# A change to a kernel

A Trainium2 kernel in raw Bass. Each change is traced through the code before it is run; then its result is given, and at the end why.

## The inputs

From the reference program:

~~~python
kernel_name = 'mk_flamingo_gated_d2_seqx_r4_6a0ac6'
~~~

The reference program's inputs, by name, type and shape:

~~~text
x: float32 [8, 512, 256]
ctx_1024: float32 [8, 512, 256]
mask_Bx1xS2_if1: int32 [8, 1, 512]
g_xattn: float32 [2]
g_ffn: float32 [2]
L0_xattn_wq: float32 [256, 256]
L0_xattn_bq: float32 [256]
L0_xattn_wk: float32 [256, 256]
L0_xattn_bk: float32 [256]
L0_xattn_wv: float32 [256, 256]
L0_xattn_bv: float32 [256]
L0_xattn_wo: float32 [256, 256]
L0_xattn_bo: float32 [256]
L0_ffn_wg: float32 [256, 8]
L0_ffn_fc1_w: float32 [8, 1024, 256]
L0_ffn_fc1_b: float32 [8, 1024]
L0_ffn_fc2_w: float32 [8, 1024, 256]
L0_ffn_fc2_b: float32 [8, 256]
L0_ffn_ln_gamma: float32 [256]
L0_ffn_ln_beta: float32 [256]
L1_xattn_q_map: float32 [256, 256]
L1_xattn_k_map: float32 [256, 256]
L1_xattn_v_map: float32 [256, 256]
L1_xattn_output_map: float32 [256, 256]
L1_ffn_weight: float32 [256, 256]
L1_ffn_bias: float32 [256]
~~~

## The kernel

This version passes the check below. Parts that the changes do not touch are left out, as marked.

~~~python
from contextlib import ExitStack
import concourse.bass as bass
from concourse import mybir
F32 = mybir.dt.float32
BF16 = mybir.dt.bfloat16
F32R = mybir.dt.float32r
I32 = mybir.dt.int32
ACT = mybir.ActivationFunctionType
ALU = mybir.AluOpType
AX = mybir.AxisListType
ds = bass.ds
P = 128
B, SEQ, D = 8, 512, 256
TPB = SEQ // P
NT = B * TPB
N = B * SEQ
KD = D // P
H, DH = 16, 16
G, HG = 4, 4
E, FF = 8, 1024
KF = FF // P
CAP = 2 * int(1.25 * ((N + E - 1) // E))
ZROWS = E * CAP // (P * B)
CHUNK = 256
NCH = CAP // CHUNK
VW = DH + 1
TERM_ROWS = 3 * DH
MASK_ROWS = TERM_ROWS + 2
ROWS = MASK_ROWS + 2
HALF = P // 2
# ... lines 31 to 56 left out
        self.sem, self.k = sem, 0
# ... lines 58 to 60 left out
def build(nc, a, out, stop=99):
    ctx = ExitStack()
    with ctx:
        S = Shared()
        S.nc, S.a, S.out, S.w = nc, a, out, {}
        S.sem = lambda name: ctx.enter_context(nc.semaphore(name))
        S.stage_sems, S.sems_ctx = [], ExitStack()
        def sb(name, shape, dt=F32):
            return ctx.enter_context(nc.sbuf_tensor(name, shape, dt))
        def dram(name, shape, dt=F32):
            return nc.dram_tensor(name, shape, dt).ap()
        ctx.enter_context(nc.allow_non_contiguous_dma(reason="small vectors, head-wise rows"))
        S.X = sb("X", [P, NT, D])
        S.BIG = sb("BIG", [P, NT, D])
        S.ident = sb("ident", [P, P])
        S.identb = sb("identb", [P, P], BF16)
        S.onesb = sb("onesb", [P, P], BF16)
        S.triu = sb("triu", [P, P], BF16)
        S.rank8 = sb("rank8", [P, E])
        S.half = sb("half", [P, TPB])
        S.tg = sb("tg", [P, 4])
        for w in ("wq0", "wk0", "wv0", "wo0", "wq1", "wk1", "wv1", "wo1"):
            S.w[w] = sb(w, [P, KD, D])
        S.w["wg"] = sb("wg", [P, KD, E])
        S.w["bq"] = sb("bq", [P, KD])
        S.w["bk"] = sb("bk", [P, KD])
        for w in ("bv_b", "bo_b", "gamma_b", "beta_b", "fb_b"):
            S.w[w] = sb(w, [P, D])
        S.b1T = sb("b1T", [P, E * KF])
        S.idx = sb("idx", [P, 2, NT])
        S.gate = sb("gate", [P, 2, NT])
        S.logit = sb("logit", [P, NT, E])
        S.onehot = sb("onehot", [P, 2 * E, NT], BF16)
        S.row_put = sb("row_put", [P, 2, NT], I32)
        S.row_get = sb("row_get", [P, 2, NT], I32)
        S.amax = sb("amax", [P, B])
        S.wrscale = sb("wrscale", [P, 1])
        S.qs = [dram(f"qs{l}", (H, 2, DH, N)) for l in range(2)]
# ... lines 99 to 105 stand in the diff
        S.ybuf = dram("ybuf", (E * CAP + P, D))
        stages = [setup, project, lambda S: attention(S, 0), route, place, experts, combine,
                  lambda S: attention(S, 1), merge, quantise]
        for n, stage in enumerate(stages):
# ... lines 110 to 112 left out
def scope(S, n):
    ctx = ExitStack()
    nc = S.nc
    return (ctx, lambda name, shape, dt=F32: ctx.enter_context(nc.sbuf_tensor(f"{n}_{name}", shape, dt)),
            lambda name, shape, dt=F32: ctx.enter_context(nc.psum_tensor(f"{n}_{name}", shape, dt)),
            lambda name, keep=False: S.sem(f"{n}_{name}") if keep else stage_sem(S, f"{n}_{name}"))
# ... lines 119 to 122 left out
    for sem in S.stage_sems:
        e.sem_clear(sem)
    S.stage_sems = []
def setup(S):
    nc, a = S.nc, S.a
    ctx, sb, ps, sem = scope(S, "s")
    with ctx:
        raw = [sb(f"raw{j}", [P, KD, D]) for j in range(4)]
        b1raw = sb("b1raw", [E * KF, P])
        mi = sb("mi", [B, SEQ], I32)
        mf = sb("mf", [B, 2, SEQ])
        mparts = sb("mparts", [B, 2, SEQ], F32R)
        mzero = sb("mzero", [B, 2, SEQ], F32R)
        mone = sb("mone", [B, 2, SEQ], F32R)
        gl = sb("gl", [P, 4])
        pw = [ps(f"pw{j}", [P, KD, KD, P]) for j in range(4)]
        pb = ps("pb", [P, E * KF])
        S.ld_c, S.ld_x = sem("ld_c"), sem("ld_x")
        ld_raw, ld, ld_mask, ld_g = sem("ld_raw"), sem("ld"), sem("ld_mask"), sem("ld_g")
        id0, idd, tr, ev, vc, st = sem("id0"), sem("idd"), sem("tr"), sem("ev"), sem("vc"), sem("st")
        with nc.Block() as block:
            @block.sync
            def _(e):
                for j, w in enumerate(("L0_xattn_wq", "L0_xattn_wk", "L0_xattn_wv", "L0_xattn_wo")):
                    e.dma_start(raw[j][:, :, :], a[w].rearrange("(t p) c -> p t c", p=P)).then_inc(ld_raw, 16)
                e.dma_start(b1raw[:, :], a["L0_ffn_fc1_b"].rearrange("e (j p) -> (e j) p", p=P)).then_inc(ld_raw, 16)
# ... lines 149 to 155 stand in the diff
                               ("wv1", "L1_xattn_v_map"), ("wo1", "L1_xattn_output_map"), ("wg", "L0_ffn_wg")):
                    e.dma_start(S.w[w][:, :, :], a[src].rearrange("(k p) o -> p k o", p=P)).then_inc(ld, 16)
                    n += 1
                for w, src in (("bq", "L0_xattn_bq"), ("bk", "L0_xattn_bk")):
                    e.dma_start(S.w[w][:, :], a[src].rearrange("(k p) -> p k", p=P)).then_inc(ld, 16)
                    n += 1
                for w, src in (("bv_b", "L0_xattn_bv"), ("bo_b", "L0_xattn_bo"), ("gamma_b", "L0_ffn_ln_gamma"),
                               ("beta_b", "L0_ffn_ln_beta"), ("fb_b", "L1_ffn_bias")):
# ... lines 164 to 169 stand in the diff
                    e.dma_start(S.extra[l][2:4, :].rearrange("s (b t) -> b s t", b=B), mone[:, :, :].bitcast(F32)).then_inc(st, 16)
                if past(16 * n):
                    e.wait_ge(ld, 16 * n)
                e.wait_ge(st, 64)
            @block.gpsimd
            def _(e):
                e.memset(S.ident[:, :], 0.0).then_inc(id0, 1)
                e.memset(S.onesb[:, :], 1.0).then_inc(id0, 1)
                e.memset(S.half[:, :], -0.5).then_inc(idd, 1)
                e.wait_ge(id0, 2)
                e.affine_select(out=S.ident[:, :], in_=S.ident[:, :], compare_op=ALU.not_equal, fill=1.0,
                                base=0, pattern=[[-1, P]], channel_multiplier=1).then_inc(idd, 1)
                e.affine_select(out=S.triu[:, :], in_=S.onesb[:, :], compare_op=ALU.is_ge, fill=0.0,
                                base=0, pattern=[[1, P]], channel_multiplier=-1).then_inc(idd, 1)
                e.iota(S.rank8[:, :], pattern=[[-1, E]], base=E, channel_multiplier=0,
                       allow_small_or_imprecise_dtypes=True).then_inc(idd, 1)
            @block.tensor
            def _(e):
                e.wait_ge(idd, 4)
                e.wait_ge(ld_raw, 80)
                for j in range(4):
                    for k in range(KD):
                        for t in range(KD):
                            e.transpose(pw[j][:, k, t, :], raw[j][:, t, k * P:(k + 1) * P], S.ident[:, :]).then_inc(tr, 1)
                e.transpose(pb[:, :], b1raw[:, :], S.ident[0:E * KF, 0:E * KF]).then_inc(tr, 1)
            @block.scalar
            def _(e):
                e.wait_ge(ld_g, 32)
                e.activation(S.tg[:, :], gl[:, :], ACT.Tanh).then_inc(ev, 1)
                for j, w in enumerate(("wq0", "wk0", "wv0", "wo0")):
                    if past(4 * j + 4):
                        e.wait_ge(tr, 4 * j + 4)
                    e.activation(S.w[w][:, :, :], pw[j][:, :, :, :], ACT.Copy, scale=0.25 if w == "wq0" else 1.0).then_inc(ev, 1)
                e.wait_ge(tr, 17)
                e.activation(S.b1T[:, :], pb[:, :], ACT.Copy).then_inc(ev, 1)
            @block.vector
            def _(e):
# ... lines 207 to 210 left out
                e.tensor_scalar(mf[:, 0, :], mi[:, :], 0.0, -1.0, ALU.not_equal, ALU.add).then_inc(c.up(), 1)
                e.wait_ge(c.sem, c.k)
                e.tensor_scalar(mf[:, 1, :], mf[:, 0, :], 1.0e9, None, ALU.mult).then_inc(c.up(), 1)
                e.wait_ge(c.sem, c.k)
                e.tensor_copy(mparts[:, 0, :], mf[:, 1, :]).then_inc(c.up(), 1)
                e.wait_ge(c.sem, c.k)
# ... lines 217 to 226 stand in the diff
    def __init__(self, S, sb, sem, n="", sets=2):
        self.S, self.sets = S, sets
        self.stats6 = sb(f"stats{n}", [P, TPB, 6])
# ... lines 230 to 250 left out
    def apply(self, e, b, j, src, dst):
# ... lines 252 to 255 left out
        for t in range(TPB):
            e.tensor_scalar(dst[:, t, :], src[:, t, :], self.mv[j][:, t, 0:1], self.rstd[j][:, t:t + 1],
                            ALU.subtract, ALU.mult).then_inc(self.normed, 1)
# ... lines 259 to 261 left out
def store_parts(e, dst, b, parts, count):
    hpt = P // DH
    for s in range(2):
        for t in range(KD):
            e.dma_start(dst[t * hpt:(t + 1) * hpt, s, :, ds(b * SEQ, SEQ)], parts[s][:, t, :].bitcast(F32)).then_inc(count, 16)
def project(S):
# ... lines 268 to 278 stand in the diff
        jobs = ("k0", "k1", "q0")
        order = ("k0", "v0", "k1", "v1", "q0")
        full = {j: sb(f"full_{j}", [P, KD, SEQ]) for j in jobs}
# ... lines 282 to 288 stand in the diff
        ev = {j: sem(f"ev_{j}") for j in order}
# ... lines 290 to 302 left out
        def evicted(e, j, b):
            m = b * len(order) + order.index(j) - 3
# ... lines 305 to 319 stand in the diff
            if j[0] == "v":
                l = int(j[1])
                e.wait_ge(ev[j], b + 1)
                e.dma_start(S.vs[l][ds(b * SEQ, SEQ), :].rearrange("(t p) c -> p t c", p=P),
                            va[l][:, :, :, :].rearrange("p t h c -> p t (h c)")).then_inc(kst[j], 16)
            else:
                e.wait_ge(cutl[j], b + 1)
                store_parts(e, dst[j], b, parts[j], kst[j])
# ... lines 328 to 337 stand in the diff
                for j in ("v0", "v1"):
                    e.wait_ge(kst[j], 16 * B)
                for j in jobs:
                    e.wait_ge(kst[j], 64 * B)
            @block.tensor
            def _(e):
# ... lines 344 to 352 left out
                def values(j, b, src):
                    evicted(e, j, b)
                    for t in range(TPB):
                        for k in range(KD):
                            for px, pw in PASSES:
                                last = e.matmul(tokens_bank(j, b)[:, t, :], src[px][:, k, t * P:(t + 1) * P], w[j][pw][:, k, :],
                                                start=(k == 0 and (px, pw) == PASSES[0]),
# ... lines 360 to 369 stand in the diff
                    turn(e, S, pT, hn).then_inc(turned, 1)
                turn_context(0)
                e.wait_ge(wlo, 5)
                for b in range(B):
# ... lines 374 to 381 left out
                    e.wait_ge(tpl, 2 * b + 2)
# ... lines 383 to 390 stand in the diff
                    if b:
                        e.wait_ge(kst["k1"], 64 * b)
                    e.tensor_tensor(parts["k1"][LO][:, :, :], full["k1"][:, :, :], parts["k1"][HI][:, :, :],
                                    ALU.subtract).then_inc(cutl["k1"], 1)
            @block.scalar
            def _(e):
                e.activation(bq4[:, :], S.w["bq"][:, :], ACT.Copy, scale=0.25).then_inc(one, 1)
                e.wait_ge(one, 2)
                for n, j in enumerate(raw):
                    e.activation(w[j][HI], raw[j][:, :, :], ACT.Copy).then_inc(whi, 1)
                def high_turned(m, dst, job):
                    b = m // 2
                    e.wait_ge(turned, m + 1)
                    if b:
                        e.wait_ge(pj[job], b)
                    e.activation(dst[HI][:, :, :], pT[:, :, :], ACT.Copy).then_inc(tph, 1)
# ... lines 407 to 412 left out
                for b in range(B):
# ... lines 414 to 423 left out
                    e.activation(va[1][:, :, :, 0:DH], tokens_bank("v1", b).rearrange("p t (h c) -> p t h c", h=H),
# ... lines 425 to 435 left out
            def _(e):
                e.memset(va[0][:, :, :, DH:VW], 1.0).then_inc(vc, 1)
                e.memset(va[1][:, :, :, DH:VW], 1.0).then_inc(vc, 1)
                e.wait_ge(vc, 2)
                e.memset(mb[:, :], 0.0).then_inc(one, 1)
                e.wait_ge(one, 2)
                def prepare(b):
# ... lines 443 to 449 stand in the diff
                    if b:
                        e.wait_ge(turned, 2 * b)
                    nb.apply(e, b, 0, S.X[:, ds(b * TPB, TPB), :], hn)
                def low_turned(m, dst):
                    e.wait_ge(tph, m + 1)
                    e.tensor_tensor(dst[LO][:, :, :], pT[:, :, :], dst[HI][:, :, :], ALU.subtract).then_inc(tpl, 1)
                def low(j, b):
                    e.wait_ge(cuth[j], b + 1)
                    e.tensor_tensor(parts[j][LO][:, :, :], full[j][:, :, :], parts[j][HI][:, :, :],
                                    ALU.subtract).then_inc(cutl[j], 1)
                prepare(0)
                apply(0)
                for n, j in enumerate(raw):
                    e.wait_ge(whi, n + 1)
                    e.tensor_tensor(w[j][LO], raw[j][:, :, :], w[j][HI], ALU.subtract).then_inc(wlo, 1)
                low_turned(0, cT)
                for b in range(B):
                    e.wait_ge(mke, b + 1)
# ... lines 468 to 470 left out
                    for t in range(KD):
                        e.scalar_tensor_tensor(out=full["k0"][:, t, :], in0=bank("k0", b)[:, t, :], scalar=S.w["bk"][:, t:t + 1],
                                               in1=mb[:, :], op0=ALU.add, op1=ALU.mult).then_inc(ev["k0"], 1)
# ... lines 474 to 486 left out
def out_rows(S, b, g):
    r, kd = (g % 2) * HALF, g // 2
    return S.BIG[r:r + HALF, b * TPB + kd * KD:b * TPB + (kd + 1) * KD, :].rearrange("p t d -> p (t d)")
def attended(S, b, k, t):
    return S.BIG[:, b * TPB + k * KD:b * TPB + (k + 1) * KD, :].rearrange("p t d -> p (t d)")[:, t * P:(t + 1) * P]
class Division:
    EARLY = B - 2
    def __init__(self, S, l):
        self.S, self.l, self.ctx = S, l, ExitStack()
        sb = lambda name, shape: self.ctx.enter_context(S.nc.sbuf_tensor(f"d{l}_{name}", shape, F32))
        self.den, self.rec = sb("den", [P, B * G, DH]), sb("rec", [P, B * G, DH])
# ... lines 498 to 502 left out
    def store(self, e, b):
        e.wait_ge(self.inverted, b + 1)
        for g in range(G):
            e.dma_start(self.S.dens[self.l][b, g % 2, :, g // 2, :].rearrange("h (x c) -> h x c", c=DH),
                        self.rec[:, b * G + g, :]).then_inc(self.put[b % 2], 16)
    def broadcast(self, e, b):
        e.wait_ge(self.put[b % 2], 16 * G * (b // 2 + 1))
        if b >= 2:
            e.wait_ge(self.scaled, b - 1)
        for x in range(2):
            rows = self.S.dens[self.l][b, x].rearrange("h (o k) t -> h o (k t)", o=1)
            e.dma_start(self.wide[b % 2][x * HALF:(x + 1) * HALF, :, :].rearrange("p k t -> p (k t)"),
                        rows.broadcast_to([HG, DH, KD * SEQ])).then_inc(self.spread[b % 2], 16)
    def scale(self, e, b):
        e.wait_ge(self.spread[b % 2], 32 * (b // 2 + 1))
        rows = self.S.BIG[:, tiles(b), :].rearrange("p (k t) d -> p k (t d)", k=KD)
        e.tensor_tensor(rows, rows, self.wide[b % 2][:, :, :], ALU.mult).then_inc(self.scaled, 1)
def attention(S, l):
    nc = S.nc
    S.division = division = Division(S, l)
    ctx, sb, ps, sem = scope(S, f"a{l}")
    U = 2 * TPB
    NG = B * G
# ... lines 526 to 532 stand in the diff
        k = [sb(f"k{j}", [P, 2, SEQ], F32R) for j in range(G)]
# ... lines 534 to 540 stand in the diff
        pout = [ps(f"pout{j}", [P, SEQ]) for j in range(2)]
# ... lines 542 to 553 stand in the diff
        def max_bank(m):
            return ring[(m if m < AHEAD else AHEAD + 2 * (m - AHEAD)) % 3]
        def score_bank(s):
# ... lines 557 to 562 stand in the diff
                    at = slice(b * SEQ, (b + 1) * SEQ)
                    for hh in range(2):
                        r, heads = HALF * hh, slice(g * HG + hh, (g + 1) * HG, 2)
                        e.dma_start(k[j][r:r + 2 * DH, :, :].bitcast(F32),
                                    S.ks[l][heads, 0:2, :, at].rearrange("h s d t -> (s d) h t")).then_inc(ld[j], 16)
                        e.dma_start(q[j][r + DH:r + 3 * DH, :, :].bitcast(F32),
                                    S.qs[l][heads, 0:2, :, at].rearrange("h s d t -> (s d) h t")).then_inc(ld[j], 16)
                        e.dma_start(k[j][r + 2 * DH:r + 3 * DH, :, :].bitcast(F32),
                                    S.ks[l][heads, 0, :, at].rearrange("h d t -> d h t")).then_inc(ld[j], 16)
                        e.dma_start(q[j][r:r + DH, :, :].bitcast(F32),
                                    S.qs[l][heads, 0, :, at].rearrange("h d t -> d h t")).then_inc(ld[j], 16)
                        e.dma_start(k[j][r + TERM_ROWS:r + MASK_ROWS, :, :].bitcast(F32),
                                    S.extra[l][0:2, at].rearrange("s (o t) -> s o t", o=1).broadcast_to([2, 2, SEQ])
                                    ).then_inc(ld[j], 16)
                def load_ones(j):
                    ones = S.extra[l][2:4, 0:2 * SEQ].rearrange("s (o t) -> s o t", o=2)
                    for hh in range(2):
                        r = HALF * hh
                        e.dma_start(q[j][r + TERM_ROWS:r + MASK_ROWS, :, :].bitcast(F32), ones).then_inc(ld_ones, 16)
                        e.dma_start(k[j][r + MASK_ROWS:r + ROWS, :, :].bitcast(F32), ones).then_inc(ld_ones, 16)
                def load_v(b):
                    if b >= 2:
# ... lines 585 to 598 stand in the diff
                for j in range(1, G):
                    load_ones(j)
# ... lines 601 to 667 stand in the diff
                    n, i = m // U, m % U
                    j, t, p = n % G, i // 2, i % 2
                    if i == 0:
                        e.wait_ge(ld[j], LOADS * (n // G + 1))
                    for hh in range(2):
                        at = slice(HALF * hh, HALF * hh + MASK_ROWS)
                        mm = e.matmul(max_bank(m)[:, hh, :], q[j][at, p, t * P:(t + 1) * P], k[j][at, p, :],
                                      start=True, stop=True)
                    mm.then_inc(maxed, 1)
# ... lines 677 to 683 stand in the diff
                                      start=True, stop=True)
                    mm.then_inc(scored, 1)
                def values(n, t, half):
                    b, g = n // G, n % G
                    if t == 0 and half == 0:
                        if g == 0:
                            e.wait_ge(ld_v[b % 2], 16 * (b // 2 + 1))
                        if n >= 2:
                            e.wait_ge(taken, n - 1)
                    e.wait_ge(exped, n * U + 2 * t + 2)
                    at = slice(half * D, (half + 1) * D)
                    for h in range(HG):
                        mm = e.matmul(pout[n % 2][32 * h:32 * h + VW, at], v[b % 2][:, t, g * HG + h, :], pexp[t][:, h, at],
                                      start=(t == 0 and half == 0), stop=(t == TPB - 1 and half == 1))
                    mm.then_inc(summed, 1)
                e.wait_ge(ld_ones, 64 * G)
                for m in range(AHEAD):
                    if m >= 3:
                        e.wait_ge(reduced, m - 2)
                    max_unit(m)
                e.wait_ge(clear, 2)
                e.wait_ge(reduced, AHEAD - 2)
# ... lines 706 to 729 left out
            def _(e):
                def take_outputs(n):
                    e.wait_ge(summed, (n + 1) * U)
                    if n >= 2:
                        e.wait_ge(oput[n % 2], 16 * (n // 2))
                    e.activation(osb[n % 2][:, :], pout[n % 2][:, :], ACT.Copy).then_inc(taken, 1)
                for n in range(NG):
                    for i in range(U):
                        t, p = i // 2, i % 2
                        e.wait_ge(scored, n * U + i + 1)
                        if p == 0 and n:
                            e.wait_ge(summed, (n - 1) * U + 2 * t + 2)
                        e.activation(pexp[t][:, 2 * p:2 * p + 2, :], score_bank(n * U + i)[:, :, :], ACT.Exp).then_inc(exped, 1)
                        if i == 3 and n:
                            take_outputs(n - 1)
                take_outputs(NG - 1)
            @block.vector
            def _(e):
                for j in range(2):
                    e.memset(pout[j][:, :], 0.0).then_inc(clear, 1)
                def reduce(m):
                    n, t, p = m // U, m % U // 2, m % 2
                    if m % U == 0 and n >= 2:
                        e.wait_ge(cut, 2 * (n - 1))
                    e.wait_ge(maxed, m + 1)
# ... lines 755 to 774 stand in the diff
    for k in range(KD):
        for t in range(TPB):
            last = e.transpose(out[:, k, t * P:(t + 1) * P], src[:, t, k * P:(k + 1) * P], S.ident[:, :])
    return last
# ... lines 779 to 783 left out
def over_tiles(v, n=TPB):
    return v[:, :].rearrange("p (o d) -> p o d", o=1).broadcast_to([P, n, D])
# ... lines 786 to 790 left out
def route(S):
    nc = S.nc
    ctx, sb, ps, sem = scope(S, "r")
    with ctx:
# ... lines 795 to 799 left out
        yd, upd, trh, hte, ld, lkept = (sem(x) for x in ("yd", "upd", "trh", "hte", "ld", "lkept"))
# ... lines 801 to 828 left out
            def _(e):
                for b in range(B):
                    e.wait_ge(trh, b + 1)
                    if b:
                        e.wait_ge(ld, b)
                    e.activation(hT[:, :, :], pH[:, :, :], ACT.Copy).then_inc(hte, 1)
            @block.sync
            def _(e):
                for b in range(S.division.EARLY, B):
                    S.division.store(e, b)
                for b in range(S.division.EARLY, B):
                    S.division.broadcast(e, b)
            @block.gpsimd
            def _(e):
                for b in range(B):
                    nb.power(e, b, b % 2)
                    if b < 2:
                        S.division.scale(e, S.division.EARLY + b)
# ... lines 847 to 864 left out
def place(S):
    nc = S.nc
    ctx, sb, ps, sem = scope(S, "l")
    SET = 2
    sem = lambda name, keep=True: S.sem(f"l_{name}")
    S.fc = ExpertWeights(S)
    with ctx:
# ... lines 872 to 875 left out
        sel, pos, keep, off, spare, t1, t2, t3, t4 = (sb(x, [P, 2, NT]) for x in (
            "sel", "pos", "keep", "off", "spare", "t1", "t2", "t3", "t4"))
        rows = [sb(f"rows{j}", [P, TPB, D]) for j in range(SET)]
        at = [sb(f"at{j}", [P, 2, TPB], I32) for j in range(SET)]
# ... lines 880 to 882 left out
        pC, pT = ps("pC", [P, 2 * E, NT]), ps("pT", [P, 2 * E, NT])
# ... lines 884 to 889 left out
            def _(e):
                e.wait_ge(chosen, 1)
                flat = S.onehot[:, :, :].rearrange("p e t -> p (e t)")
                e.matmul(pC[:, :, :].rearrange("p e t -> p (e t)"), S.triu[:, :], flat, start=True, stop=True).then_inc(mm, 1)
                e.matmul(pT[:, :, :].rearrange("p e t -> p (e t)"), S.onesb[:, :], flat, start=True, stop=True).then_inc(mm, 1)
                for w in range(S.fc.GROUPS):
                    S.fc.turn_fc1(e, 0, 0, w)
            @block.sync
            def _(e):
                S.fc.load_fc1(e, 0)
                S.fc.load_fc2(e, 0)
                S.fc.load_fc1(e, 1)
                S.fc.load_fc2(e, 1)
            @block.scalar
            def _(e):
                e.wait_ge(vc, 2)
                e.activation(ex[:, :, :], less[:, :, :], ACT.Exp).then_inc(exd, 1)
                @loop(e, B // SET)
                def _(i):
                    for j in range(SET):
                        if past(16 * 2 * TPB * i):
                            e.wait_ge(put[j], 16 * 2 * TPB * i)
                        e.activation(rows[j][:, :, :], S.BIG[:, ds((i * SET + j) * TPB, TPB), :], ACT.Copy).then_inc(copied[j], 1)
# ... lines 913 to 1005 left out
                def _(i):
                    for j in range(SET):
                        if past(16 * 2 * TPB * i):
                            e.wait_ge(put[j], 16 * 2 * TPB * i)
                        e.tensor_copy(at[j][:, :, :], S.row_put[:, :, ds((i * SET + j) * TPB, TPB)]).then_inc(listed[j], 1)
                        if i == 0 and j == SET - 1:
                            work_ahead()
# ... lines 1013 to 1020 left out
                def _(i):
                    for j in range(SET):
                        if past(i + 1):
                            e.wait_ge(copied[j], i + 1)
                        if past(i + 1):
                            e.wait_ge(listed[j], i + 1)
                        for kk in range(2):
                            for t in range(TPB):
                                e.indirect_dma_start(S.disp[:, :], bass.IndirectOffsetOnAxis(ap=at[j][:, kk, t:t + 1], axis=0),
                                                     rows[j][:, t, :], None).then_inc(put[j], 16)
# ... lines 1031 to 1034 left out
    S.sems_ctx = ExitStack()
class ExpertWeights:
    GROUPS = 4
    def __init__(self, S):
        self.S, self.ctx = S, ExitStack()
        sb = lambda name, shape, dt=F32: self.ctx.enter_context(S.nc.sbuf_tensor(f"fc_{name}", shape, dt))
# ... lines 1041 to 1073 left out
    def cut_fc2(self, e, n, x, w):
# ... lines 1075 to 1077 left out
        at = slice(2 * w, 2 * w + 2)
        cut(e, self.w2[x][HI][:, at, :], self.w2[x][LO][:, at, :], self.raw2[:, at, :], self.w2e,
            2 * (n * self.GROUPS + w))
def cut(e, hi, lo, src, count, before):
# ... lines 1082 to 1085 left out
def experts(S):
    nc, a = S.nc, S.a
    ctx, sb, ps, sem = scope(S, "e")
    with ctx:
# ... lines 1090 to 1094 left out
        rows = [S.w["wq0"], S.w["wk0"]]
# ... lines 1096 to 1109 left out
                def _(i):
                    body(e, i, False)
                body(e, E // 2 - 1, True)
            return run
        with nc.Block() as block:
# ... lines 1115 to 1141 left out
            def _(e):
# ... lines 1143 to 1151 left out
                def body(e, i, last):
                    for x in range(2):
                        n = i * 2 + x
                        for ch in range(NCH):
                            mi = x * NCH + ch
# ... lines 1157 to 1217 left out
            def _(e):
# ... lines 1219 to 1222 left out
                def body(e, i, last):
                    for x in range(2):
                        n = i * 2 + x
                        for ch in range(NCH):
                            mi = x * NCH + ch
# ... lines 1228 to 1265 left out
def combine(S):
    nc = S.nc
    ctx, sb, ps, sem = scope(S, "c")
    with ctx:
        at = [sb(f"at{j}", [P, 2, TPB], I32) for j in range(2)]
# ... lines 1271 to 1303 left out
                def _(i, j, k):
                    nb1.power(e, i, 0)
                    if inside(i + 2):
                        list_rows(i + 2, j, k + 1)
                        gather(j)
                    nb2.power(e, i, j)
# ... lines 1310 to 1389 left out
            def _(e):
                @loop(e, B)
                def _(b):
                    if past(2 * b + 2):
                        e.wait_ge(cutq, 2 * b + 2)
                    store_parts(e, S.qs[1], b, parts, qst)
                e.wait_ge(qst, 64 * B)
# ... lines 1397 to 1403 left out
def merge(S):
    nc = S.nc
    ctx, sb, ps, sem = scope(S, "m")
    with ctx:
# ... lines 1408 to 1415 left out
        ldw, wred, wvc, wtr, wte, biased, xb = (sem(x) for x in ("ldw", "wred", "wvc", "wtr", "wte", "biased", "xb"))
# ... lines 1417 to 1419 left out
            def _(e):
                e.dma_start(w[:, :, :], S.a["L1_ffn_weight"].rearrange("(t p) c -> p t c", p=P)).then_inc(ldw, 16)
                for b in range(S.division.EARLY, B):
                    S.division.store(e, b)
                for b in range(S.division.EARLY, B):
                    S.division.broadcast(e, b)
                e.wait_ge(ldw, 16)
# ... lines 1427 to 1441 left out
            def _(e):
                e.wait_ge(wtr, 1)
                e.activation(quantised_weight(S), pW[:, :, :], ACT.Copy).then_inc(wte, 1)
# ... lines 1445 to 1450 left out
                def _(i, j, k):
                    if inside(i):
                        nb.power(e, i, j)
                    if i < 2:
                        S.division.scale(e, S.division.EARLY + i)
                    if inside(i - 2):
                        nb.wait(e, i - 2)
                        x = S.X[:, tiles(i - 2), :]
                        e.tensor_tensor(x, x, over_tiles(S.w["fb_b"]), ALU.add).then_inc(xb, 1)
# ... lines 1460 to 1505 left out
    ctx, sb, ps, sem = scope(S, "q")
# ... lines 1507 to 1526 left out
            def _(e):
                @loop(e, B // 2)
                def _(i):
                    for j in range(2):
                        if past(i * 2 + j + 1):
                            e.wait_ge(fin, i * 2 + j + 1)
                        e.dma_start(S.out[ds(i * 2 + j, 1), :, :].rearrange("o (t p) d -> p (o t) d", p=P),
                                    o[j][:, :, :]).then_inc(st[j], 16)
                for j in range(2):
                    if past(16 * (B // 2)):
                        e.wait_ge(st[j], 16 * (B // 2))
            @block.gpsimd
            def _(e):
                e.wait_ge(vc, 1)
                e.partition_all_reduce(amg[:, :], am[:, :], P, bass.bass_isa.ReduceOp.max).then_inc(red, 1)
                @loop(e, B // 2)
                def _(i):
                    for j in range(2):
                        if past(i * ROUNDED + MASKED):
                            e.wait_ge(sc[j], i * ROUNDED + MASKED)
                        make_m(e, m[j][:, :, :], m[j][:, :, :]).then_inc(sc[j], 1)
# ... lines 1548 to 1657 left out
~~~

## The check

Each version is built for the chip and then run in the instruction-level simulator with its race detector on. The run must end, and the outputs must be finite and agree with the reference within bounds. A version can fail by a data race, a semaphore race, a deadlock, NaN or inf, wrong values, a read of memory that it has not written, or a refusal by the build. The simulator fills memory that was never written with NaN and refuses most reads of bytes that still belong to an earlier tile.

## Change 1, to the kernel above

~~~diff
--- before.py
+++ after.py
@@ -99,7 +99,6 @@
         S.ks = [dram(f"ks{l}", (H, 2, DH, N)) for l in range(2)]
         S.vs = [dram(f"vs{l}", (N, H * VW)) for l in range(2)]
         S.extra = [dram(f"extra{l}", (4, N)) for l in range(2)]
-        S.maxima = [dram(f"maxima{l}", (2, P // 32, 2, 2, 2 * TPB, 32)) for l in range(2)]
         S.outs = [dram(f"outs{l}", (B * G, HG, 32, SEQ)) for l in range(2)]
         S.dens = [dram(f"dens{l}", (B, 2, HG, KD, SEQ)) for l in range(2)]
         S.disp = dram("disp", (E * CAP + 2 * N, D))
@@ -149,7 +148,7 @@
                 e.dma_start(mi[:, :], a["mask_Bx1xS2_if1"][:, 0, :]).then_inc(ld_mask, 16)
                 e.dma_start(gl[:, 0:2], a["g_xattn"].rearrange("(o n) -> o n", o=1).broadcast_to([P, 2])).then_inc(ld_g, 16)
                 e.dma_start(gl[:, 2:4], a["g_ffn"].rearrange("(o n) -> o n", o=1).broadcast_to([P, 2])).then_inc(ld_g, 16)
-                load_context(S, e, 0)
+                load_context(S, e, 0, S.ld_c)
                 load_tokens(S, e, 0)
                 n = 0
                 for w, src in (("wq1", "L1_xattn_q_map"), ("wk1", "L1_xattn_k_map"),
@@ -164,6 +163,9 @@
                     e.dma_start(S.w[w][:, :],
                                 a[src].rearrange("(o n) -> o n", o=1).broadcast_to([P, D])).then_inc(ld, 16)
                     n += 1
+                load_context(S, e, 1, S.ld_c)
+                for b in range(1, B):
+                    load_tokens(S, e, b)
                 e.wait_ge(vc, 7)
                 for l, rows in ((0, mparts), (1, mzero)):
                     e.dma_start(S.extra[l][0:2, :].rearrange("s (b t) -> b s t", b=B), rows[:, :, :].bitcast(F32)).then_inc(st, 16)
@@ -217,10 +219,10 @@
                 e.tensor_tensor(mparts[:, 1, :], mf[:, 1, :], mparts[:, 0, :], ALU.subtract).then_inc(c.up(), 1)
                 e.wait_ge(idd, 4)
                 e.tensor_copy(S.identb[:, :], S.ident[:, :]).then_inc(c.up(), 1)
-def context_buffer(S):
-    return S.BIG[:, 0:TPB, :]
-def load_context(S, e, b):
-    e.dma_start(context_buffer(S), S.a["ctx_1024"][ds(b, 1), :, :].rearrange("o (t p) c -> p (o t) c", p=P)).then_inc(S.ld_c, 16)
+def context_buffer(S, b):
+    return S.BIG[:, (b % 2) * TPB:(b % 2 + 1) * TPB, :]
+def load_context(S, e, b, count):
+    e.dma_start(context_buffer(S, b), S.a["ctx_1024"][ds(b, 1), :, :].rearrange("o (t p) c -> p (o t) c", p=P)).then_inc(count, 16)
 def load_tokens(S, e, b):
     e.dma_start(S.X[:, ds(b * TPB, TPB), :], S.a["x"][ds(b, 1), :, :].rearrange("o (t p) c -> p (o t) c", p=P)).then_inc(S.ld_x, 16)
 class Norm:
@@ -268,11 +270,10 @@
     nc, a = S.nc, S.a
     ctx, sb, ps, sem = scope(S, "p")
     with ctx:
-        cin = context_buffer(S)
         cT = [sb(f"cT{p}", [P, KD, SEQ], F32R) for p in ("hi", "lo")]
         hn = sb("hn", [P, TPB, D])
         hT = [sb(f"hT{p}", [P, KD, SEQ], F32R) for p in ("hi", "lo")]
-        mi = sb("mi", [P, SEQ], I32)
+        mi = sb("mi", [P, B, SEQ], I32)
         mb = sb("mb", [P, SEQ])
         bq4 = sb("bq4", [P, KD])
         nb = Norm(S, sb, sem, sets=1)
@@ -282,7 +283,7 @@
         va = [sb(f"va{l}", [P, TPB, H, VW]) for l in range(2)]
         pT = ps("pT", [P, KD, SEQ])
         pJ = [ps(f"pJ{j}", [P, KD, SEQ]) for j in range(3)]
-        one, ld_x, ld_c, ld_m = sem("one"), S.ld_x, S.ld_c, sem("ld_m")
+        one, ld_x, ld_m, ld_c = sem("one"), S.ld_x, sem("ld_m", keep=True), sem("ld_c", keep=True)
         turned, tph, tpl, mke = (sem(x) for x in ("turned", "tph", "tpl", "mke"))
         vc = sem("vc")
         pj = {j: sem(f"pj_{j}") for j in order}
@@ -305,15 +306,6 @@
             if m >= 0:
                 jj = order[m % len(order)]
                 e.wait_ge(ev[jj], (m // len(order) + 1) * EV[jj])
-        def load(e, b):
-            if b:
-                e.wait_ge(turned, 2 * b - 1)
-                load_context(S, e, b)
-                e.wait_ge(mke, b)
-            e.dma_start(mi[:, :], a["mask_Bx1xS2_if1"][ds(b, 1), 0, :].broadcast_to([P, SEQ])).then_inc(ld_m, 16)
-            if b:
-                e.wait_ge(ld_x, 16 * b)
-                load_tokens(S, e, b)
         def store(e, j, b):
             if b < 0:
                 return
@@ -328,10 +320,7 @@
         with nc.Block() as block:
             @block.sync
             def _(e):
-                load(e, 0)
                 for b in range(B):
-                    if b + 1 < B:
-                        load(e, b + 1)
                     for j, by in (("q0", 1), ("k0", 0), ("v0", 0), ("k1", 0), ("v1", 0)):
                         store(e, j, b - by)
                 store(e, "q0", B - 1)
@@ -360,10 +349,13 @@
                                                 stop=(k == KD - 1 and (px, pw) == PASSES[-1]))
                     last.then_inc(pj[j], 1)
                 def turn_context(b):
-                    e.wait_ge(ld_c, 16 * b + 16)
+                    if b < 2:
+                        e.wait_ge(S.ld_c, 16 * b + 16)
+                    else:
+                        e.wait_ge(ld_c, 16 * (b - 1))
                     if b:
                         e.wait_ge(tpl, 2 * b)
-                    turn(e, S, pT, cin).then_inc(turned, 1)
+                    turn(e, S, pT, context_buffer(S, b)).then_inc(turned, 1)
                 def turn_tokens(b):
                     nb.wait(e, b)
                     e.wait_ge(tpl, 2 * b + 1)
@@ -383,8 +375,13 @@
                     product("q0", b, hT)
             @block.gpsimd
             def _(e):
+                for b in range(B):
+                    e.dma_start(mi[:, b, :], a["mask_Bx1xS2_if1"][b:b + 1, 0, :].broadcast_to([P, SEQ])).then_inc(ld_m, 16)
                 nb.power(e, 0, 0)
                 for b in range(B):
+                    if b + 2 < B:
+                        e.wait_ge(turned, 2 * b + 1)
+                        load_context(S, e, b + 2, ld_c)
                     if b + 1 < B:
                         nb.power(e, b + 1, 0)
                     e.wait_ge(cuth["k1"], b + 1)
@@ -443,7 +440,7 @@
                     e.wait_ge(ld_m, 16 * b + 16)
                     if b:
                         e.wait_ge(ev["k0"], b * KD)
-                    e.tensor_scalar(mb[:, :], mi[:, :], 0.0, None, ALU.not_equal).then_inc(mke, 1)
+                    e.tensor_scalar(mb[:, :], mi[:, b, :], 0.0, None, ALU.not_equal).then_inc(mke, 1)
                     e.wait_ge(ld_x, 16 * b + 16)
                     nb.stats(e, b, 0, S.X[:, ds(b * TPB, TPB), :])
                 def apply(b):
@@ -526,7 +523,7 @@
     COLS = HG * TPB
     BLOCK = 32
     LOADS = 16 * 10
-    AHEAD = 2 * U
+    AHEAD = 2 * U - 2
     PAIRED = NG * U - AHEAD
     with ctx:
         q = [sb(f"q{j}", [P, 2, SEQ], F32R) for j in range(G)]
@@ -534,7 +531,7 @@
         v = [sb(f"v{j}", [P, TPB, H, VW]) for j in range(2)]
         pexp = [sb(f"pexp{t}", [P, HG, SEQ]) for t in range(TPB)]
         nmax = [sb(f"nmax{j}", [P, COLS]) for j in range(2)]
-        nparts = sb("nparts", [P, 2 * COLS], F32R)
+        nparts = [sb(f"nparts{j}", [P, 2 * COLS], F32R) for j in range(2)]
         nT = [sb(f"nT{j}", [P, BLOCK]) for j in range(2)]
         osb = [sb(f"osb{j}", [P, SEQ]) for j in range(2)]
         ring = [ps(f"ring{j}", [P, 2, SEQ]) for j in range(3)]
@@ -542,12 +539,11 @@
         if l == 0:
             zeros, zeroed, cleared = sb("zeros", [P, ZROWS, D]), sem("zeroed"), sem("cleared", keep=True)
             biased, added = sem("biased"), sem("added")
-        ld_ones, clear = sem("ld_ones"), sem("clear")
-        ld = [sem(f"ld{j}") for j in range(G)]
-        ld_v = [sem(f"ld_v{j}") for j in range(2)]
-        mrow = [sem(f"mrow{j}", keep=True) for j in range(G)]
+        ld_ones, clear = sem("ld_ones", keep=True), sem("clear")
+        ld = [sem(f"ld{j}", keep=True) for j in range(G)]
+        ld_v = [sem(f"ld_v{j}", keep=True) for j in range(2)]
+        mrow = [sem(f"mrow{j}") for j in range(G)]
         maxed, reduced, cut, nturned = (sem(x) for x in ("maxed", "reduced", "cut", "nturned"))
-        mput = [sem(f"mput{j}", keep=True) for j in range(2)]
         scored, exped, summed, taken = (sem(x) for x in ("scored", "exped", "summed", "taken"))
         oput = [sem(f"oput{j}") for j in range(2)]
         oback = [sem(f"oback{j}") for j in range(2)]
@@ -557,6 +553,53 @@
             return ring[(AHEAD + 1 + 2 * s if s < PAIRED else AHEAD + PAIRED + s) % 3]
         with nc.Block() as block:
             @block.sync
+            def _(e):
+                def subtract_maxima(n):
+                    j = n % G
+                    e.wait_ge(nturned, n + 1)
+                    if n >= G:
+                        e.wait_ge(scored, (n - G + 1) * U)
+                    for x in range(2):
+                        r = HALF * x + MASK_ROWS
+                        rows = q[j][r:r + 2, :, :].bitcast(F32).rearrange("s p (t i c) -> s (p t) i c", i=P // BLOCK, c=BLOCK)
+                        for i in range(P // BLOCK):
+                            c = i * BLOCK + x * COLS
+                            e.dma_start(rows[:, :, i, :], nT[n % 2][c:c + COLS, :]).then_inc(mrow[j], 16)
+                def store_outputs(n):
+                    e.wait_ge(taken, n + 1)
+                    e.dma_start(S.outs[l][n, :, :, :], osb[n % 2][:, :]).then_inc(oput[n % 2], 16)
+                def load_outputs(n):
+                    e.wait_ge(oput[n % 2], 16 * (n // 2 + 1))
+                    e.dma_start(out_rows(S, n // G, n % G), S.outs[l][n, :, 0:DH, :]).then_inc(oback[n // G % 2], 16)
+                    e.dma_start(division.den[:, n, :], S.outs[l][n, :, DH, :].rearrange("h (x c) -> h x c", c=DH)
+                                ).then_inc(oback[n // G % 2], 16)
+                subtract_maxima(0)
+                if l == 0:
+                    e.wait_ge(zeroed, 1)
+                    e.dma_start(S.ybuf[E * CAP:E * CAP + P, :], zeros[:, 0, :]).then_inc(cleared, 16)
+                for n in range(NG):
+                    if n + 1 < NG:
+                        subtract_maxima(n + 1)
+                    if n:
+                        store_outputs(n - 1)
+                    if n >= 2:
+                        load_outputs(n - 2)
+                    if n >= 2 * G and n % G == 0:
+                        division.store(e, n // G - 2)
+                    if n >= 2 * G and n % G == 1:
+                        division.broadcast(e, n // G - 2)
+                    if l == 0 and n % G == 2:
+                        b = n // G
+                        e.dma_start(S.disp[b * ZROWS * P:(b + 1) * ZROWS * P, :].rearrange("(p r) d -> p r d", p=P),
+                                    zeros[:, :, :]).then_inc(cleared, 16)
+                store_outputs(NG - 1)
+                load_outputs(NG - 2)
+                load_outputs(NG - 1)
+                for j in range(2):
+                    e.wait_ge(oback[j], 32 * G * (B // 2))
+                if l == 0:
+                    e.wait_ge(cleared, 16 * (B + 1))
+            @block.gpsimd
             def _(e):
                 def load(n):
                     b, g, j = n // G, n % G, n % G
@@ -585,14 +628,6 @@
                         e.wait_ge(summed, (b - 1) * G * U)
                     e.dma_start(v[b % 2][:, :, :, :].rearrange("p t h c -> p t (h c)"),
                                 S.vs[l][b * SEQ:(b + 1) * SEQ, :].rearrange("(t p) c -> p t c", p=P)).then_inc(ld_v[b % 2], 16)
-                def store_outputs(n):
-                    e.wait_ge(taken, n + 1)
-                    e.dma_start(S.outs[l][n, :, :, :], osb[n % 2][:, :]).then_inc(oput[n % 2], 16)
-                def load_outputs(n):
-                    e.wait_ge(oput[n % 2], 16 * (n // 2 + 1))
-                    e.dma_start(out_rows(S, n // G, n % G), S.outs[l][n, :, 0:DH, :]).then_inc(oback[n // G % 2], 16)
-                    e.dma_start(division.den[:, n, :], S.outs[l][n, :, DH, :].rearrange("h (x c) -> h x c", c=DH)
-                                ).then_inc(oback[n // G % 2], 16)
                 load(0)
                 load_ones(0)
                 load(1)
@@ -601,67 +636,21 @@
                 load_v(0)
                 load(2)
                 load(3)
+                if l == 0:
+                    e.memset(zeros[:, :, :], 0.0).then_inc(zeroed, 1)
+                    e.tensor_scalar(S.w["bo_b"][:, :], S.w["bo_b"][:, :], S.tg[:, 0:1], None, ALU.mult).then_inc(biased, 1)
+                    e.wait_ge(biased, 1)
                 for n in range(NG):
                     if n % G == 1 and n // G + 1 < B:
                         load_v(n // G + 1)
-                    if n:
-                        store_outputs(n - 1)
-                    if n >= 2:
-                        load_outputs(n - 2)
-                    if n >= 2 * G and n % G == 0:
-                        division.store(e, n // G - 2)
-                    if n >= 2 * G and n % G == 1:
-                        division.broadcast(e, n // G - 2)
                     if n + G < NG:
                         e.wait_ge(scored, (n + 1) * U)
                         load(n + G)
-                store_outputs(NG - 1)
-                load_outputs(NG - 2)
-                load_outputs(NG - 1)
-                for j in range(2):
-                    e.wait_ge(oback[j], 32 * G * (B // 2))
-            @block.gpsimd
-            def _(e):
-                def subtract_maxima(n):
-                    j = n % G
-                    e.wait_ge(reduced, (n + 1) * U)
-                    if n:
-                        e.wait_ge(nturned, n)
-                    halves = nparts[:, :].rearrange("p (x s c) -> p x s c", x=2, s=2)
-                    whole = nmax[n % 2][:, :].rearrange("p (x c) -> p x c", x=2)
-                    e.tensor_copy(halves[:, :, 0, :], whole).then_inc(cut, 1)
-                    e.wait_ge(cut, 2 * n + 1)
-                    e.tensor_tensor(halves[:, :, 1, :], whole, halves[:, :, 0, :], ALU.subtract).then_inc(cut, 1)
-                    e.wait_ge(nturned, n + 1)
-                    if n >= 2:
-                        e.wait_ge(mrow[(n - 2) % G], 32 * ((n - 2) // G + 1))
-                    e.dma_start(S.maxima[l][n % 2].rearrange("i x s m c -> (i x s m) c"), nT[n % 2][:, :]).then_inc(mput[n % 2], 16)
-                    if n >= G:
-                        e.wait_ge(scored, (n - G + 1) * U)
-                    e.wait_ge(mput[n % 2], 16 * (n // 2 + 1))
-                    for x in range(2):
-                        r = HALF * x + MASK_ROWS
-                        e.dma_start(q[j][r:r + 2, :, :].bitcast(F32).rearrange("s p (t i c) -> s (p t) i c", i=P // BLOCK, c=BLOCK),
-                                    S.maxima[l][n % 2][:, x].rearrange("i s m c -> s m i c")).then_inc(mrow[j], 16)
-                if l == 0:
-                    e.memset(zeros[:, :, :], 0.0).then_inc(zeroed, 1)
-                    e.tensor_scalar(S.w["bo_b"][:, :], S.w["bo_b"][:, :], S.tg[:, 0:1], None, ALU.mult).then_inc(biased, 1)
-                    e.wait_ge(zeroed, 1)
-                    e.wait_ge(biased, 1)
-                    e.dma_start(S.ybuf[E * CAP:E * CAP + P, :], zeros[:, 0, :]).then_inc(cleared, 16)
-                for n in range(NG):
-                    subtract_maxima(n)
-                    if l == 0 and n % G == 0:
-                        b = n // G
-                        e.dma_start(S.disp[b * ZROWS * P:(b + 1) * ZROWS * P, :].rearrange("(p r) d -> p r d", p=P),
-                                    zeros[:, :, :]).then_inc(cleared, 16)
-                    if l == 0 and n % G == 2:
+                    if l == 0 and n % G == 1:
                         x = S.X[:, tiles(n // G), :]
                         e.tensor_tensor(x, x, over_tiles(S.w["bo_b"]), ALU.add).then_inc(added, 1)
                     if n >= 2 * G and n % G == 2:
                         division.scale(e, n // G - 2)
-                if l == 0:
-                    e.wait_ge(cleared, 16 * (B + 1))
             @block.tensor
             def _(e):
                 def max_unit(m):
@@ -677,7 +666,7 @@
                 def score_unit(n, i):
                     j, t, p = n % G, i // 2, i % 2
                     if i == 0:
-                        e.wait_ge(mrow[j], 32 * (n // G + 1))
+                        e.wait_ge(mrow[j], 16 * 2 * (P // BLOCK) * (n // G + 1))
                     for hh in range(2):
                         at = slice(HALF * hh, HALF * hh + ROWS)
                         mm = e.matmul(score_bank(n * U + i)[:, hh, :], k[j][at, p, t * P:(t + 1) * P], q[j][at, p, :],
@@ -755,20 +744,25 @@
                     e.tensor_reduce(nmax[n % 2][:, :].rearrange("p (x y t) -> p x y t", x=2, y=2)[:, :, p, t],
                                     max_bank(m)[:, :, :], AX.X, ALU.max, negate=True).then_inc(reduced, 1)
                 def turn_maxima(n):
+                    halves = nparts[n % 2][:, :].rearrange("p (x s c) -> p x s c", x=2, s=2)
+                    whole = nmax[n % 2][:, :].rearrange("p (x c) -> p x c", x=2)
+                    e.wait_ge(reduced, (n + 1) * U)
+                    e.tensor_copy(halves[:, :, 0, :], whole).then_inc(cut, 1)
+                    e.wait_ge(cut, 2 * n + 1)
+                    e.tensor_tensor(halves[:, :, 1, :], whole, halves[:, :, 0, :], ALU.subtract).then_inc(cut, 1)
+                    if n >= 2:
+                        e.wait_ge(mrow[(n - 2) % G], 16 * 2 * (P // BLOCK) * ((n - 2) // G + 1))
                     e.wait_ge(cut, 2 * n + 2)
-                    if n >= 2:
-                        e.wait_ge(mput[n % 2], 16 * (n // 2))
-                    e.transpose(nT[n % 2][:, :], nparts[:, :].bitcast(F32)).then_inc(nturned, 1)
+                    e.transpose(nT[n % 2][:, :], nparts[n % 2][:, :].bitcast(F32)).then_inc(nturned, 1)
                 for m in range(NG * U):
                     reduce(m)
-                    if m % U == 1 and m >= U:
-                        turn_maxima(m // U - 1)
+                    if m % U == U - 1:
+                        turn_maxima(m // U)
                     n = m // U - 2
                     if m % U == 4 and n % G == 3 and n > G:
                         b = n // G - 1
                         e.wait_ge(oback[b % 2], 32 * G * (b // 2 + 1))
                         division.invert(e, b)
-                turn_maxima(NG - 1)
 def tiles(b):
     return ds(b * TPB, TPB)
 def turn(e, S, out, src):
~~~

### Trace

1. Hunks in order.
- DRAM `S.maxima` goes.
- Setup: `load_context` takes a counter; context 1 and tokens 1..7 are now issued there, on `S.ld_c` and `S.ld_x`.
- `context_buffer(S, b)` alternates between two TPB-wide parts of `S.BIG`.
- Project: `mi` becomes [P, B, SEQ]; new kept `ld_m` and `ld_c`; the sync `load` helper is removed with its waits; `turn_context` waits on `S.ld_c` for b < 2, otherwise on `ld_c`; gpsimd issues the masks and contexts 2..7; `mb` reads `mi[:, b, :]`.
- Attention: `AHEAD` is 14; `nparts` becomes two buffers; `mput` goes; maxima go from `nT` to `q` by eight DMAs on sync; q/k/v loads move to gpsimd; the cut moves to vector; `mrow` counts change.

2. Names in attention. `nparts[n % 2]` is written by the vector `tensor_copy` and `tensor_tensor` before `e.transpose` reads it. No printed line uses `S.maxima` or `mput` afterwards. `zeros` is written by the gpsimd memset, and sync waits `zeroed >= 1` before its first DMA from it. The later `disp` DMAs follow that wait on sync. This closes.

3. Shapes of the direct maxima DMA. HG = 4 and TPB = 4 give COLS = 16, so `nparts` has 32 columns, split into x=2, s=2, c=8. A 32x32 block transpose of [128, 32] puts column q of token block i at partition 32i+q. For x=1, i=3 the source is partitions 112..127, which hold (s, m) in 2x8 rows of 32 tokens. The destination is s (2), (p t) (8), c (32), 512 elements each side. Steps for p and t are 512 and 128 elements with four t, so they merge. The destination takes partitions from dim 0 and the source too. A similar split of one side's dimensions exists in the store to `out_rows`, [4,16,512] against [64,512]. Values land where m = p*4+t, which matches the `y t` layout in `nmax`. No fault.

4. `mrow` counts. Each group issues 2 * 4 = 8 DMAs of 16, so 128. The score waits `16 * 2 * (P // BLOCK) * (n // G + 1)`: 128 for n=0, 256 for n=4. Can group 4 add to `mrow[0]` while the wait for 128 is open? Sync first waits `scored >= 8` for n=4, and all scores of group 0 follow the wait for 128. The vector wait for `mrow[(n-2) % G]` at n=2 needs 128 as well. Each wait is for a full batch, so partial arrivals of its eight DMAs do no harm.

5. Does the new order in attention deadlock? U = 8. `AHEAD` = 14 max units run first. Vector turns group 0 after m=7, cut reaches 2 and nturned 1, and sync fills `q[0]`. Score 0 may then start. Group 1 needs m=15, two interleaved units on. Group 2 turns at m=23 and needs `mrow[0]` at 128, which was needed for the first score already. Sync at n=3 runs `subtract_maxima(4)`: nturned 5 (m=39) and scored 8; about 25 scores precede that max unit. Group 4's max units need `ld[0]` = 320, issued by gpsimd once scored reaches 8. At the last group, m=255 leads score 31*8 comfortably. The exact interleave in lines 706 onward is not printed; the printed parts give no cycle.

6. Reuse in attention. `nT[n % 2]` is overwritten at n=2 only after the `mrow` wait for group 0. `nmax[n % 2]` is overwritten after `cut >= 2 * (n - 1)`. `nparts[0]` is rewritten at n=2 on the same vector engine; its previous reader, transpose 0, is proved finished by `mrow[0]` only for the transpose, since the tensor_copy precedes that wait. The `reduced >= 24` wait is fed by later vector instructions, and `reduce(m)` for m=16 waited `cut`. This is not the strongest concern.

7. Context buffers in project. Contexts 0 and 1 go to different halves. Context 2 goes to half 0 after `turned >= 1`, the turn of context 0. Context 3 goes to half 1 after `turned >= 3`, the turn of context 1. The data reuse is ordered. BIG is not used otherwise in the printed part of project.

8. Counting on `S.ld_x`. In setup, `load_tokens(S, e, 0)` is followed by `for b in range(1, B): load_tokens(S, e, b)`, each `.then_inc(S.ld_x, 16)`. No wait on `ld_x` stands between them: only `vc`, the total of `ld` and `st` are waited for, afterwards. So eight DMAs, 128 in all, are in flight on one semaphore. `prepare(0)` waits `ld_x >= 16`, `prepare(1)` 32, a middle one (b=4) 80, and the last 128. The removed lines had `e.wait_ge(ld_x, 16 * b)` before `load_tokens(S, e, b)`, although every b writes its own part of X; that wait held the increments to one DMA at a time. Does queue order replace it? The Trainium skill's DMA page says a DMA's 16 are sixteen engines finishing independently, that completion is not FIFO per issuing engine, and that two DMAs in flight sharing one semaphore let the wait pass early. So the wait for 32 can be met by seven engines of token load 1 missing and seven increments of load 2 present. The last wait, for the total, is sound.

9. Does the `ld` total wait at the end of setup prove token loads landed? It counts weight DMAs issued before tokens 1..7, so it proves nothing about them. The `st` wait covers the `extra` stores, again other DMAs, which the same page does not order with the loads. This does not close step 8.

10. The same form elsewhere. `S.ld_c` gets contexts 0 and 1 without a wait between, and `turn_context(0)` waits 16. Gpsimd issues eight masks on `ld_m` back to back, and vector waits `ld_m >= 16 * b + 16`: 16, 32, up to 128. On the new `ld_c`, context 3 is issued after `turned >= 3` while context 2 may be in flight; `turn_context(2)` waits 16. Before the change, masks were held by `mke >= b` and contexts by `turned >= 2b - 1`, each of which implied the previous load had been waited for. `S.ld_x`, `ld_m` and the new `ld_c` now admit several increments for one wait.

11. Space. `mi` grows by 14 KiB per partition in project and `nparts` by 128 bytes in attention. Left-out lines prevent a total.

12. Weighing. The attention rewrite holds in counts, shapes and reuse. The token, context and mask counters lose the waits that serialised their increments. That condition is present on every schedule as an unordered increment against a partial wait; a read of data not yet landed is its possible consequence. The forecast is a semaphore race, reported in setup or project.

Verdict before the run: it fails with a semaphore race (chance of passing: 14 in 100).

### Result

The version failed with a semaphore race.

~~~text
SemaphoreRace: DVE (I-1498) waits for semaphore $118 p_ld_m >= 16, which can be met by Pool (I-1214) (incremented it to 16) and also by Pool (I-1221) (incremented it to 128): on hardware the wait may pass after either.
~~~

## Trying a fix

Step 10 found this fault: `I-1214` and `I-1221` are the first and eighth Pool mask loads (16 and 128), and `I-1498` is the `ld_m` wait for 16. Steps 8 and 10 name the same slip on `S.ld_x` and `ld_c`; all three need mending.

~~~diff
--- before.py
+++ after.py
@@ -351,5 +351,5 @@
                 def turn_context(b):
                     if b < 2:
-                        e.wait_ge(S.ld_c, 16 * b + 16)
+                        e.wait_ge(S.ld_c, 32)
                     else:
                         e.wait_ge(ld_c, 16 * (b - 1))
@@ -382,4 +382,6 @@
                     if b + 2 < B:
                         e.wait_ge(turned, 2 * b + 1)
+                        if b:
+                            e.wait_ge(ld_c, 16 * b)
                         load_context(S, e, b + 2, ld_c)
                     if b + 1 < B:
@@ -438,9 +440,9 @@
                 e.wait_ge(one, 2)
                 def prepare(b):
-                    e.wait_ge(ld_m, 16 * b + 16)
+                    e.wait_ge(ld_m, 16 * B)
                     if b:
                         e.wait_ge(ev["k0"], b * KD)
                     e.tensor_scalar(mb[:, :], mi[:, b, :], 0.0, None, ALU.not_equal).then_inc(mke, 1)
-                    e.wait_ge(ld_x, 16 * b + 16)
+                    e.wait_ge(ld_x, 16 * B)
                     nb.stats(e, b, 0, S.X[:, ds(b * TPB, TPB), :])
                 def apply(b):
~~~

Masks, tokens and the first two contexts are now waited for by their totals, 128, 128 and 32, so no increment is left uncounted. On `ld_c`, before context b + 2 exactly b loads were issued, so the new wait for 16 * b can be met and orders the next increments. No semaphore or space is added. The remaining risk is a fault hidden in attention, whose interleave is partly left out; its printed counts and reuse hold. Chance of passing: 77 in 100.

The patched version passed the check.

The run confirms that the four counters together pass the check; no hunk was run alone, and no chip ran the patched version. The patch cures the fault but adds more order than needed. `prepare(0)` now waits for all eight masks and tokens, and `turn_context(0)` for both contexts. That gives up first compute beside later loads, while the early issue stays. From b = 1 gpsimd also waits for contexts 2 to b + 1 before loading context b + 2; this wait is not surplus, since it orders each later increment after those that the partial waits on `ld_c` count.

## Why change 1 failed

The deciding rule is in the Trainium skill's DMA page: sixteen engines finish independently, and DMAs in flight together on one semaphore can pass a partial wait early. Before the change, `e.wait_ge(mke, b)` held each mask load back until the previous one had been waited for. The page records stale reads on trn2 in one test program of this form, so a chip could build `mb` from mask data that has not landed. That harm was not run.

The trace in hindsight. The forecast of a semaphore race was right, and step 10 names the reported counter, with the rule worked on `ld_x` in step 8. Those two steps decide the case. The other counters in steps 8 and 10 are not in the message; the patched version changes the waits on all of them, but no run tested one alone. Step 5 leaned on the left-out interleave. Step 6 left the rewrite of `nparts[0]` without a closing line; the patched version passes with those lines unchanged.

To carry over. When a change issues several DMAs ahead of their consumers, check each counter for a wait that leaves out an increment ordered neither after that wait nor after the increments it counts: a removed wait that looked like buffer protection may have been what kept one DMA at a time on the semaphore.
